# A change to a kernel

A Trainium2 kernel in raw Bass. Each change is traced through the code before it is run; then its result is given, and at the end why.

## The inputs

From the reference program:

~~~python
kernel_name = 'mk_macaron_d4_jaxref_r8_46a4c3'
~~~

The reference program's inputs, by name, type and shape:

~~~text
L0_attn_x: float32 [2, 1024, 128]
L0_attn_log_A: float32 [128]
L0_attn_B_w: float32 [128, 128]
L0_attn_B_b: float32 [128]
L0_attn_C_w: float32 [128, 128]
L0_attn_C_b: float32 [128]
L0_ffn_cn_w1: float32 [128, 128]
L0_ffn_cn_b1: float32 [128]
L0_ffn_cn_w2: float32 [128, 64]
L0_ffn_cn_b2: float32 [64]
L0_ffn_cn_w3: float32 [64, 32]
L0_ffn_cn_b3: float32 [32]
L0_ffn_cn_w4: float32 [32, 1]
L0_ffn_cn_b4: float32 [1]
L0_ffn_gc_w1: float32 [128, 64]
L0_ffn_gc_b1: float32 [64]
L0_ffn_gc_w2: float32 [64, 32]
L0_ffn_gc_b2: float32 [32]
L0_ffn_gc_w3: float32 [32, 1]
L0_ffn_gc_b3: float32 [1]
L0_ffn_adaptive_range: float32 [1]
L1_attn_Wq: float32 [128, 128]
L1_attn_bq: float32 [128]
L1_attn_Wk: float32 [128, 128]
L1_attn_bk: float32 [128]
L1_attn_Wv: float32 [128, 128]
L1_attn_bv: float32 [128]
L1_attn_Wo: float32 [128, 128]
L1_attn_bo: float32 [128]
L1_ffn_router_w: float32 [128, 8]
L1_ffn_up_w: float32 [7, 128, 512]
L1_ffn_gate_w: float32 [7, 128, 512]
L1_ffn_down_w: float32 [7, 512, 128]
L1_ffn_shared_up_w: float32 [128, 512]
L1_ffn_shared_gate_w: float32 [128, 512]
L1_ffn_shared_down_w: float32 [512, 128]
L2_attn_norm_w: float32 [128]
L2_attn_norm_b: float32 [128]
L2_attn_qkv_w: float32 [384, 128]
L2_attn_qkv_b: float32 [384]
L2_attn_proj_w: float32 [128, 128]
L2_attn_proj_b: float32 [128]
L2_ffn_w1_w: float32 [512, 128]
L2_ffn_w1_s: float32 [512]
L2_ffn_w2_w: float32 [512, 128]
L2_ffn_w2_s: float32 [512]
L2_ffn_h1_w: float32 [512, 512]
L2_ffn_h1_s: float32 [512]
L2_ffn_h2_w: float32 [512, 512]
L2_ffn_h2_s: float32 [512]
L2_ffn_w3_w: float32 [128, 512]
L2_ffn_w3_s: float32 [128]
L3_attn_norm1_w: float32 [128]
L3_attn_norm2_w: float32 [128]
L3_attn_g_wq: float32 [128, 128]
L3_attn_g_kv_down: float32 [128, 32]
L3_attn_g_k_up: float32 [32, 32]
L3_attn_g_v_up: float32 [32, 32]
L3_attn_g_wo: float32 [128, 128]
L3_attn_l_wq: float32 [128, 128]
L3_attn_l_wk: float32 [128, 32]
L3_attn_l_wv: float32 [128, 32]
L3_attn_l_wo: float32 [128, 128]
L3_ffn_Wg: float32 [128, 32]
L3_ffn_W1: float32 [32, 128, 64]
L3_ffn_W2: float32 [32, 64, 128]
L3_ffn_W3: float32 [32, 128, 64]
L3_ffn_Ws1: float32 [128, 128]
L3_ffn_Ws2: float32 [128, 128]
L3_ffn_Ws3: float32 [128, 128]
~~~

## The kernel

This version passes the check below. Parts that the changes do not touch are left out, as marked.

~~~python
from contextlib import ExitStack
import numpy as np
import concourse.bass as bass
from concourse import mybir
ALU = mybir.AluOpType
ACT = mybir.ActivationFunctionType
AX = mybir.AxisListType
F32 = mybir.dt.float32
BF16 = mybir.dt.bfloat16
U16 = mybir.dt.uint16
I32 = mybir.dt.int32
P = 128
D = 128
NB, T = 2, 1024
N = NB * T
NT = N // P
CH = 512
NC = N // CH
TPC = CH // P
LN_EPS = 1e-5
PLACES = (0, 2, 1, 3)
def columns(widths):
    at, out = 0, {}
    for name, w in widths:
        out[name] = (at, w)
        at += w
    return out, at
ROW = D + 1
L0_COLS, L0_W = columns([
    ("cn_w1", 128), ("cn_w2", 64), ("cn_w3", 128), ("cn_w4", 128), ("gc_w1", 64), ("gc_w2", 32), ("gc_w3", 128),
    ("cn_b1", 1), ("cn_b2", 1), ("cn_b3", 1), ("cn_b4", 1), ("gc_b1", 1), ("gc_b2", 1), ("gc_b3", 1),
# ... lines 32 to 38 stand in the diff
L3_COLS, L3_W = columns([
    ("router", 32), ("g_q", 128), ("g_qr", 128), ("g_down", 32), ("g_k", 32), ("g_krv", 64), ("g_o", 128), ("l_qkv", 352), ("l_o", 128),
    ("gcos", 64), ("gsin", 64), ("lcos", 64), ("lsin", 64), ("norm1", 1), ("norm2", 1)])
L2_COLS, L2_W = columns([
    ("w1T", 512), ("w2T", 512), ("h1T", 2048), ("h2T", 2048), ("w3T", 512), ("s3", 128), ("s1", 4), ("s2", 4), ("sh1", 4), ("sh2", 4)])
CONST_COLS, CONST_W = columns([("ident", 128), ("twist", 128), ("first8", 8), ("earlier", 128), ("ones", 128), ("block_start", NT + 8)])
class Steps:
    def __init__(self, eng, sem):
        self.eng, self.sem, self.n = eng, sem, 0
# ... lines 48 to 55 left out
class Core:
    def __init__(self, nc, ctx):
        self.nc, self.ctx = nc, ctx
# ... lines 59 to 61 left out
        self.xn = self.xn_row[:, :, 0:D]
        self.xnT = self.sb(ctx, "xnT", [P, N])
# ... lines 64 to 66 left out
        self.zero = self.sb(ctx, "zero", [P, 8 * ROW])
# ... lines 68 to 72 left out
        self.psum = ctx.enter_context(nc.psum_tensor("psum", [P, 8, CH], F32))
    def sb(self, ctx, name, shape, dt=F32):
        return ctx.enter_context(self.nc.sbuf_tensor(name, shape, dt))
    def weight_sem(self, ctx, name):
        s = ctx.enter_context(self.nc.semaphore(name))
        self.first_stage_sem = s.num + 1
        return s
    def sem(self, ctx, name):
        s = self.nc.alloc_semaphore(name, num=self.first_stage_sem + len(self.stage_sems))
        self.stage_sems.append(s)
        return s
# ... lines 84 to 91 left out
    def c(self, name):
        a, w = CONST_COLS[name]
        return self.const[:, a:a + w]
class LayerNorm:
    BANKS = (6, 7)
    def __init__(self, core, ctx, tag, banks=BANKS, ahead=0, call=None):
        self.k = core
        self.call = call
        self.banks = banks
# ... lines 101 to 106 left out
        self.turned = core.sem(ctx, tag + "turned")
        self.xnT_ready = core.sem(ctx, tag + "xnT_ready")
# ... lines 109 to 118 left out
    def statistics(self, v, c):
# ... lines 120 to 128 left out
    def normalise(self, v, c):
        k = self.k
        v.wait_ge(self.var_ready, TPC * (c + 1 - self.ahead))
        v.wait_ge(self.rstd_ready, c + 1 - self.ahead)
        for t in range(TPC * c, TPC * (c + 1)):
            v.tensor_scalar(k.xn[:, t, :], k.x[:, t, :], k.meanvar[:, t, 0:1], k.rstd[:, t:t + 1],
                            ALU.subtract, ALU.mult).then_inc(self.xn_ready, 1)
    def vector(self, v):
        self.statistics(v, self.ahead)
        for c in range(self.ahead, NC):
            if c + 1 < NC:
                self.statistics(v, c + 1)
            self.normalise(v, c)
    def pool(self, g):
        k = self.k
        for c in range(self.ahead, NC):
            a, b = TPC * c, TPC * (c + 1)
            g.wait_ge(self.var_ready, b - TPC * self.ahead)
            g.tensor_scalar(k.rstd[:, a:b], k.meanvar[:, a:b, 1], LN_EPS, None, ALU.add).then_inc(self.eps_added, 1)
            g.wait_ge(self.eps_added, c + 1 - self.ahead)
            g.tensor_tensor(k.rstd[:, a:b], k.rstd[:, a:b], k.mhalf[:, a:b], ALU.pow).then_inc(self.rstd_ready, 1)
    def tensor(self, pe, c):
        k = self.k
        if c >= 2:
            pe.wait_ge(self.xnT_ready, c - 1)
# ... lines 154 to 165 stand in the diff
        if rms_eps:
            self.square = core.sb(ctx, tag + "square", [P, NT])
            self.square_step = core.sem(ctx, tag + "square_step")
        self.stat_step = core.sem(ctx, tag + "stat_step")
        self.var_ready = core.sem(ctx, tag + "var_ready")
# ... lines 171 to 173 left out
    def statistics(self, v, c):
# ... lines 175 to 183 left out
    def normalise(self, v, c):
# ... lines 185 to 208 left out
class FrontNorm:
    def __init__(self, core, ctx, tag, on_scalar=False, places=PLACES):
# ... lines 211 to 221 left out
        self.turned = core.sem(ctx, tag + "turned")
        self.xnT_ready = core.sem(ctx, tag + "xnT_ready")
    def tiles(self, p):
        return range(TPC * self.places[p], TPC * (self.places[p] + 1))
    def statistics(self, v, p):
        k = self.k
        for t in self.tiles(p):
            v.bn_stats(k.stats[:, t, :], k.x[:, t, :]).then_inc(self.stat_step, 1)
        for i, t in enumerate(self.tiles(p)):
            v.wait_ge(self.stat_step, TPC * p + i + 1)
            v.bn_aggr(k.meanvar[:, t, :], k.stats[:, t, :]).then_inc(self.var_ready, 1)
# ... lines 233 to 246 left out
    def vector(self, v, p):
        k = self.k
        v.wait_ge(self.var_ready, TPC * (p + 1))
        v.wait_ge(self.rstd_ready, p + 1)
        for t in self.tiles(p):
            v.tensor_scalar(k.xn[:, t, :], k.x[:, t, :], k.meanvar[:, t, 0:1], k.rstd[:, t:t + 1],
                            ALU.subtract, ALU.mult).then_inc(self.xn_ready, 1)
    def scalar(self, act, p):
        k = self.k
        act.wait_ge(self.rstd_ready, p + 1)
        for t in self.tiles(p):
            act.activation(k.xn[:, t, :], k.x[:, t, :], ACT.Identity, bias=self.minus[:, t:t + 1],
                           scale=k.rstd[:, t:t + 1]).then_inc(self.xn_ready, 1)
    def turn(self, pe, p, bank):
        k = self.k
        for i, t in enumerate(self.tiles(p)):
            pe.wait_ge(self.xn_ready, TPC * p + i + 1)
            ins = pe.transpose(k.psum[:, bank, i * P:(i + 1) * P], k.xn[:, t, :], k.c("ident"))
        ins.then_inc(self.turned, 1)
# ... lines 266 to 286 left out
def later_loads(core, sp, dram, loads, sorted_x, routed_y, cleared, shared_load):
    for tile, name, sem in loads:
        sp.dma_start(tile, dram[name]).then_inc(sem, 16)
    tile, src, sem = shared_load
    sp.dma_start(tile, src).then_inc(sem, 16)
    sp.wait_ge(core.zero_set, 1)
    for call in range(2):
        for rows in (sorted_x[call], routed_y[call][0:sorted_x[call].shape[0], :]):
            K, W = rows.shape[0] // (8 * P), 8 * rows.shape[1]
            zeros = core.zero[:, 0:W].unsqueeze(1).broadcast_to([P, K, W])
            sp.dma_start(rows.rearrange("(k p r) w -> p k (r w)", p=P, r=8), zeros).then_inc(cleared, 16)
def front_stage(core, w0, w0_in, w0_rest, first, later, tag):
# ... lines 299 to 306 left out
    HALF = P // 2
    def w(name, rows=P):
        a, n = L0_COLS[name]
        return w0[0:rows, a:a + n]
    with ExitStack() as ctx:
        norms = [FrontNorm(core, ctx, f"{tag}n{k}_", on_scalar=k in (1, 2)) for k in range(3)]
# ... lines 313 to 329 left out
        table = core.sb(ctx, tag + "table", [P, 1])
# ... lines 331 to 392 left out
        def _(v):
# ... lines 394 to 430 left out
            def product(cyc, p):
                v.wait_ge(gate_ready, cyc * NC + p + 1)
                v.scalar_tensor_tensor(prod[:, p, :], gate[:, p, :], slope[:, 0:1], halves[:, p, :], ALU.mult, ALU.mult).then_inc(prod_ready, 1)
# ... lines 434 to 780 left out
def top1_stage(core, ahead, w1, w1_in, dram_experts, shared, shared_in, sorted_x, routed_y, cleared, scattered, returned, call, tag, later=False):
# ... lines 782 to 785 left out
    BLOCKS = (N + (E - 1) * (P - 1)) // P
# ... lines 787 to 794 left out
        ln = LayerNorm(core, ctx, tag, ahead=ahead)
# ... lines 796 to 800 left out
        total = core.sb(ctx, tag + "total", [P, NT])
# ... lines 802 to 809 left out
        table = core.sb(ctx, tag + "table", [P, BLOCKS], I32)
# ... lines 811 to 828 left out
        table_ready = core.sem(ctx, tag + "table_ready")
# ... lines 830 to 953 left out
            def turn(k):
                pe.wait_ge(rows_in[group_of[k]], 16)
                if k:
                    pe.wait_ge(rowsT_ready, k)
                pe.transpose(core.psum[:, TURN, 0:P], rows[:, k, 0:D], core.c("ident")).then_inc(turn_pe, 1)
# ... lines 959 to 1047 left out
            s.chain(v.tensor_tensor_scan(flat(ends), core.c("ones"), flat(taken), 0.0, ALU.mult, ALU.add))
# ... lines 1049 to 1108 left out
def mlp_stage(core, w2, w2_in, tag, ahead, norms, call=None):
    nc = core.nc
    HT = 4
    HALF = HT // 2
# ... lines 1113 to 1118 left out
    def w(name, j=0):
        a, n = L2_COLS[name]
        return w2[:, a + j * P:a + (j + 1) * P] if n > HT else w2[:, a + j:a + j + 1]
# ... lines 1122 to 1125 left out
    with ExitStack() as ctx:
        ln = LayerNorm(core, ctx, tag, ahead=ahead, call=call)
# ... lines 1128 to 1243 left out
            def product(u, bank, j, lhs, rhs, first, last):
                for k in range(HALF):
                    ins = pe.matmul(core.psum[:, bank + j, :], lhs[:, k, j * P:(j + 1) * P], rhs(k), start=first and k == 0, stop=last and k == HALF - 1, skip_group_check=True)
                ins.then_inc(product_pe, 1)
# ... lines 1248 to 1305 left out
        def _(v):
# ... lines 1307 to 1312 left out
            def part(u, t, k):
                left, right = ((source(u, k, 1), source(u, k, 0)), (source(u, HALF + k, 1), apart[:, T1, k, :]),
                               (source(u, HALF + k, 1), source(u, k, 1)), (source(u, HALF + k, 0), apart[:, T2, k, :]))[t]
                if t in (T2, T4):
                    v.wait_ge(apart_ready, parted(u, T1 if t == T2 else T2, k))
                if u:
                    v.wait_ge(product_pe, multiplied(u - 1, (P5, P6, P7, P4)[t], 1))
                v.tensor_tensor(apart[:, t, k, :], left, right, ALU.subtract).then_inc(apart_ready, 1)
# ... lines 1321 to 1394 left out
class Norm:
    BANKS = (6, 7)
    def __init__(self, core, ctx, tag, src, dst, rms=False, eps=LN_EPS, ahead=0, grow=None):
        self.ahead, self.grow = ahead, grow
        self.k, self.src, self.dst, self.rms, self.eps = core, src, dst, rms, eps
# ... lines 1400 to 1405 left out
        self.turned = core.sem(ctx, tag + "turned")
        self.xnT_ready = core.sem(ctx, tag + "xnT_ready")
    def statistics(self, v, c):
        k = self.k
        tiles = range(TPC * c, TPC * (c + 1))
        for t in tiles:
            v.bn_stats(k.stats[:, t, :], self.src[:, t, :]).then_inc(self.stat_step, 1)
        for t in tiles:
            v.wait_ge(self.stat_step, t + 1 - TPC * self.ahead)
            v.bn_aggr(k.meanvar[:, t, :], k.stats[:, t, :]).then_inc(self.var_ready, 1)
    def normalise(self, v, c):
# ... lines 1417 to 1426 left out
    def vector(self, v):
        self.statistics(v, self.ahead)
        for c in range(self.ahead, NC):
            if c + 1 < NC:
                self.statistics(v, c + 1)
            self.normalise(v, c)
# ... lines 1433 to 1457 left out
    def scalar(self, act, c, gain=1.0, bias=0.0):
        k = self.k
        act.wait_ge(self.turned, c + 1)
        act.activation(k.xnT[:, c * CH:(c + 1) * CH], k.psum[:, self.BANKS[c % 2], :], ACT.Identity, bias=bias, scale=gain).then_inc(self.xnT_ready, 1)
class Stacks:
    PARTS = 3
    GUARDS = slice(96, 96 + PARTS)
    def __init__(self, core, ctx, tag, sems, scratch, rows, key_shape, ring, ahead, pair=1):
# ... lines 1466 to 1486 left out
    def spill(self, sp, c, part_ready, first=(0, 0)):
        parts = self.PARTS
        b, at = divmod(c * CH, T)
# ... lines 1490 to 1494 left out
        if odd == self.pair - 1:
            sp.wait_ge(part_ready[1], parts * (step - first[1] + 1))
            rows = self.parts[1].shape[0] // self.pair
            for k in range(self.pair):
                b, at = divmod((step * self.pair + k) * CH, T)
# ... lines 1500 to 1503 left out
        sem = self.stack_in[slot]
# ... lines 1505 to 1517 left out
class LastSplit:
    def __init__(self, core, ctx, tag, stacks, rest):
        self.stacks, self.parts, self.rest, self.spilled = stacks, stacks.parts, rest, stacks.spilled
        self.steps = (NC - 1, NC // stacks.pair - 1)
        self.part_ready = [core.sem(ctx, f"{tag}part_ready{i}") for i in range(2)]
        self.rest_ready = [core.sem(ctx, f"{tag}rest_ready{i}") for i in range(2)]
# ... lines 1524 to 1532 left out
    def vector(self, v, p):
        for i, step in enumerate(self.steps):
            v.wait_ge(self.part_ready[i], p)
            if p > 1:
                v.wait_ge(self.rest_ready[i], p - 1)
            v.tensor_tensor(self.rest[i], self.stacks.last[i] if p == 1 else self.rest[i], self.parts[i][:, p - 1, step % 2, :],
                            ALU.subtract).then_inc(self.rest_ready[i], 1)
    def read(self, pe):
        for i in range(2):
            pe.wait_ge(self.rest_ready[i], 1)
    def sync(self, sp):
        self.stacks.spill(sp, NC - 1, self.part_ready, first=(NC - 1, NC // self.stacks.pair - 1))
class Split:
    PARTS = 3
    def __init__(self, core, ctx, tag, rows, stacks):
        self.k, self.rows, self.scratch, self.stacks = core, rows, stacks.scratch, stacks
        self.parts, self.spilled, self.pair = stacks.parts, stacks.spilled, stacks.pair
        self.rest = [core.sb(ctx, f"{tag}rest{i}", [r, CH]) for i, r in enumerate(rows)]
        self.heads_pe = [core.sem(ctx, f"{tag}heads_pe{i}") for i in range(2)]
        self.part_ready = [core.sem(ctx, f"{tag}part_ready{i}") for i in range(2)]
        self.rest_ready = [core.sem(ctx, f"{tag}rest_ready{i}") for i in range(2)]
# ... lines 1554 to 1556 left out
    def left(self, step, p):
        return (self.PARTS - 1) * step + p
# ... lines 1559 to 1567 left out
    def vector_part(self, v, step, p, i, source):
        v.wait_ge(self.part_ready[i], self.parted(step, p - 1))
        if p > 1:
            v.wait_ge(self.rest_ready[i], self.left(step, p - 1))
        elif step:
            v.wait_ge(self.rest_ready[i], self.left(step - 1, self.PARTS - 1))
        v.tensor_tensor(self.rest[i][:, :], source if p == 1 else self.rest[i][:, :], self.parts[i][:, p - 1, step % 2, :],
                        ALU.subtract).then_inc(self.rest_ready[i], 1)
    def read(self, pe, step, i):
        pe.wait_ge(self.rest_ready[i], self.left(step, 1))
        pe.wait_ge(self.part_ready[i], self.parted(step, 0))
# ... lines 1579 to 1588 left out
class BankSplit:
    PARTS = 3
    def __init__(self, core, ctx, tag, banks, stacks):
        self.k, self.banks, self.stacks = core, banks, stacks
        self.parts, self.spilled, self.pair = stacks.parts, stacks.spilled, stacks.pair
        self.minus = core.sb(ctx, tag + "minus", [P, P], BF16)
        self.minus_ready = core.sem(ctx, tag + "minus_ready")
        self.heads_pe = [core.sem(ctx, f"{tag}heads_pe{i}") for i in range(2)]
# ... lines 1597 to 1599 left out
    def pool(self, g):
        g.tensor_scalar(self.minus[:, :], self.k.c("ident"), -1.0, None, ALU.mult).then_inc(self.minus_ready, 1)
    def part(self, act, step, p, i):
        if p == 0:
            act.wait_ge(self.heads_pe[i], step + 1)
            if step >= 2:
                act.wait_ge(self.spilled[i][step % 2], 16 * (self.PARTS, self.pair)[i] * (step // 2))
        else:
            act.wait_ge(self.rest_pe[i], (self.PARTS - 1) * step + p)
        act.activation(self.parts[i][:, p, step % 2, :], self.banks[i][step % 2], ACT.Copy).then_inc(self.part_ready[i], 1)
    def subtract(self, pe, step, p, i):
        n = self.banks[i][step % 2].shape[0]
        pe.wait_ge(self.part_ready[i], self.PARTS * step + p)
        pe.matmul(self.banks[i][step % 2], self.minus[0:n, 0:n], self.parts[i][:, p - 1, step % 2, :], start=False, stop=True,
                  skip_group_check=True).then_inc(self.rest_pe[i], 1)
    def read(self, pe, step, i):
        pe.wait_ge(self.part_ready[i], self.PARTS * (step + 1))
    def sync_all(self, sp):
        half = NC // NB
        self.stacks.blank(sp, self.k.zero, self.blanked)
        for c in range(half):
            self.stacks.spill(sp, c, self.part_ready)
        self.stacks.landed(sp, half)
        self.stacks.load(sp, 0)
        for c in range(half, NC - 1):
            self.stacks.spill(sp, c, self.part_ready)
# ... lines 1626 to 1754 stand in the diff
SCALE = HD ** -0.5
GPB = HEADS // GROUP
GROUPS = NB * GPB
HALVES = T // CH
KPH = KT // HALVES
def causal_blocks():
    out = []
    for half in range(HALVES):
        for kt in range(KPH * (half + 1)):
            at = max(half * CH, kt * P)
            wide = (half + 1) * CH - at
            out.append((half, kt, at, wide, kt // KPH == half))
    return out
# ... lines 1768 to 1774 stand in the diff
    ROWS = GUARDS.start
    G = GROUP
    RING = 3
    STACK = (HALVES + PARTS) * 16
    PROBS = 4
    LAG = 2
    SLOTS = 3
    MAX_BANK = (3, 4, 5)
    O_BANK = (6, 7)
    CHAIN = G * KPH
    blocks = causal_blocks()
    BLOCKS = len(blocks)
    units = []
    first_unit = []
    for b, (half, kt, at, wide, diagonal) in enumerate(blocks):
# ... lines 1790 to 1832 left out
    with ExitStack() as ctx:
# ... lines 1834 to 1840 left out
        bias = core.sb(ctx, tag + "bias", [P, D])
        left = core.sb(ctx, tag + "left", [CHAIN, HALVES, P])
        rest = core.sb(ctx, tag + "rest", [CHAIN, 2, P])
# ... lines 1844 to 1877 left out
        def _(sp):
# ... lines 1879 to 1888 left out
            stacks.landed(sp, NC)
            for n in range(1, GROUPS):
                if RING <= n + 1 < GROUPS:
                    sp.wait_ge(score_pe, (n - 1) * UNITS)
# ... lines 1893 to 1898 stand in the diff
            s.chain(g.memset(vslot[:, :, :, :, :], 0.0))
            s.chain(g.memset(vslot[:, :, :, :, HD:HD + 1], 1.0))
            def values_in(n):
                if n >= 2:
                    g.wait_ge(pv_pe, (n - 1) * BLOCKS)
                a = n % GPB * G * HD
                src = v_all[:, n // GPB * KT:(n // GPB + 1) * KT, a:a + G * HD].rearrange("p k (h d) -> p k h d", d=HD)
                g.tensor_copy(vslot[:, n % 2, :, :, 0:HD], src).then_inc(vslot_ready, 1)
            def split(n, half, item):
# ... lines 1908 to 1911 left out
                part = left[:, half, :]
                for p in range(PARTS):
                    g.tensor_copy(most_parts[:, half, p, :], part).then_inc(split_step, 1)
                    if p < PARTS - 1:
                        g.wait_ge(split_step, done + 2 * p + 1)
                        g.tensor_tensor(rest[:, p, :], part, most_parts[:, half, p, :], ALU.subtract).then_inc(split_step, 1)
                        g.wait_ge(split_step, done + 2 * p + 2)
                        part = rest[:, p, :]
            def mask_probs(n, b):
                g.wait_ge(probs_ready, n * UNITS + first_unit[b + 1])
                part = probs[:, (n * BLOCKS + b) % PROBS, :, 0:P]
                g.affine_select(part, part, pattern=[[0, G], [1, P]], compare_op=ALU.is_ge, fill=0.0, base=0, channel_multiplier=-1).then_inc(masked, 1)
            values_in(0)
            g.wait_ge(bias_ready, 1)
            for c in range(NC):
                tiles = slice(TPC * c, TPC * (c + 1))
                g.tensor_tensor(out[:, tiles, :], out[:, tiles, :], bias[:, :].unsqueeze(1).broadcast_to([P, TPC, D]), ALU.add).then_inc(bias_added, 1)
# ... lines 1929 to 1942 left out
        def _(pe):
            pe.wait_ge(masks_in, 16)
            pe.wait_ge(w_out_in, 16)
            pe.matmul(core.psum[:, O_BANK[1], 0:D], b_out[0], b_out[1], start=True, stop=True).then_inc(bias_pe, 1)
# ... lines 1947 to 1950 left out
            def max_unit(i, n, unit):
                qt, lo, hi, h0, heads = unit
# ... lines 1953 to 1955 left out
                last = hi == (qt + 1) * P
# ... lines 1957 to 1975 left out
            def scores(n, u):
                b, h0, heads = units[u]
                half, kt, at, wide, diagonal = blocks[b]
# ... lines 1979 to 1991 left out
            def values(n, b):
                half, kt, at, wide, diagonal = blocks[b]
# ... lines 1994 to 2013 left out
            def turn(n, half):
                pe.wait_ge(o_copied, 2 * n + half + 1)
                for t in range(KPH):
                    ins = pe.transpose(core.psum[:, O_BANK[half], t * P:(t + 1) * P], o[:, half, t * P:(t + 1) * P], core.c("ident"))
                ins.then_inc(o_turned, 1)
# ... lines 2019 to 2055 left out
        def _(act):
            def exps(n, u):
                b, h0, heads = units[u]
                half, kt, at, wide, diagonal = blocks[b]
# ... lines 2060 to 2094 left out
        def _(v):
            def max_unit(i, n, unit):
                qt, lo, hi, h0, heads = unit
# ... lines 2098 to 2115 left out
            def normalise(n, half):
                v.wait_ge(o_turned, 2 * n + half + 1)
                turned = core.psum[:, O_BANK[half], :].rearrange("p (t h f) -> p t h f", h=G, f=32)
# ... lines 2119 to 2156 left out
def attend_causal_stage(core, masks, masks_in, v_all, stacks, w_out, w_out_in, out, tag, norms):
    nc = core.nc
    PARTS = Split.PARTS
    ROWS = PARTS ** 2 * HD
    G = GROUP
    RING = 3
    STACK = (HALVES + PARTS) * 16
    PROBS = 4
    LAG = 2
    SLOTS = 3
    O_BANK = (6, 7)
    blocks = causal_blocks()
    BLOCKS = len(blocks)
    units = []
    first_unit = []
    for b, (half, kt, at, wide, diagonal) in enumerate(blocks):
# ... lines 2173 to 2184 left out
    with ExitStack() as ctx:
# ... lines 2186 to 2243 left out
        def _(pe):
            pe.wait_ge(w_out_in, 16)
            def scores(n, u):
                b, h0, heads = units[u]
# ... lines 2248 to 2281 left out
            def turn(n, half):
                pe.wait_ge(o_copied, 2 * n + half + 1)
                for t in range(KPH):
                    ins = pe.transpose(core.psum[:, O_BANK[half], t * P:(t + 1) * P], o[:, half, t * P:(t + 1) * P], core.c("ident"))
                ins.then_inc(o_turned, 1)
# ... lines 2287 to 2409 left out
def attend_band_stage(core, masks, masks_in, v_all, stacks, window, w_out, w_out_in, out, also, tag):
    nc = core.nc
    PARTS = Split.PARTS
    ROWS = PARTS ** 2 * HD
    G = GROUP
    RING = 4
    STACK = (HALVES + PARTS) * 16
    PROBS = 4
    LAG = 2
    SLOTS = 3
    O_BANK = 6
    WIDE = P + window
# ... lines 2422 to 2509 left out
            def turn(n, half):
                pe.wait_ge(o_copied, 2 * n + half + 1)
                for t in range(KPH):
                    ins = pe.transpose(core.psum[:, O_BANK + half, t * P:(t + 1) * P], o[:, half, t * P:(t + 1) * P], core.c("ident"))
                ins.then_inc(o_turned, 1)
# ... lines 2515 to 2609 left out
def channels_stage(core, w4, w4_in, xr, tag, norms):
    nc = core.nc
    SCALE = 1.0 / T ** 0.5
    KT = T // P
    S_BANK, M_BANK = (4, 5), (6, 7)
    def w(name, rows=P):
        a, n = L2A_COLS[name]
        return w4[0:rows, a:a + n]
    with ExitStack() as ctx:
        last = LayerNorm(core, ctx, tag + "x_", ahead=NC - 1)
        ln = Norm(core, ctx, tag, core.xn, xr, ahead=NC - 1)
        qk = core.sb(ctx, tag + "qk", [P, NT, 2, D])
# ... lines 2622 to 2625 left out
        total = core.sb(ctx, tag + "total", [P, NB])
        qk_pe = core.sem(ctx, tag + "qk_pe")
        qk_ready = core.sem(ctx, tag + "qk_ready")
        v_pe = core.sem(ctx, tag + "v_pe")
        v_ready = core.sem(ctx, tag + "v_ready")
# ... lines 2631 to 2720 left out
                v.tensor_tensor(qk[:, t, :, :].rearrange("p i d -> p (i d)"), core.psum[:, t % 2, 0:2 * D], w("qk_b"), ALU.add).then_inc(qk_ready, 1)
# ... lines 2722 to 2740 left out
def top4_stage(core, ahead, w5, w5_in, dram_experts, dram_factor, tag):
# ... lines 2742 to 2744 left out
    HALF = P // 2
# ... lines 2746 to 2749 left out
    SLOTS, FACTORS, PRODS, HIDS = 6, 3, LAG + 2, 2
# ... lines 2751 to 2757 left out
    with ExitStack() as ctx:
        ln = LayerNorm(core, ctx, tag, banks=(0, 1), ahead=ahead)
# ... lines 2760 to 2767 left out
        top = core.sb(ctx, tag + "top", [P, NT, 8])
        total = core.sb(ctx, tag + "total", [P, NT])
        places = core.sb(ctx, tag + "places", [P, NT])
        factor = core.sb(ctx, tag + "factor", [P, NT, E])
        before = core.sb(ctx, tag + "before", [P, P])
        turned = core.sb(ctx, tag + "turned", [P, NC, P])
        spread = core.sb(ctx, tag + "spread", [P, FACTORS, N])
# ... lines 2775 to 2891 left out
            def turn():
                pe.wait_ge(factor_ready, 1)
                pe.wait_ge(ranks_read, 1)
                for c in range(NC):
                    ins = pe.transpose(core.psum[:, TURNED, c * P:(c + 1) * P], factor[:, TPC * c:TPC * (c + 1), :].rearrange("p t e -> p (t e)"), core.c("ident"))
                ins.then_inc(turn_pe, 1)
# ... lines 2898 to 2958 left out
        def _(v):
# ... lines 2960 to 2968 left out
            for t in range(NT):
                last = s.did(v.max(top[:, t, :], lp[:, t, :]))
# ... lines 2971 to 3023 left out
def gqa_project_stage(core, w5, w5_in, v_all, stacks, xr, kind, tag):
# ... lines 3025 to 3027 left out
    QK = D + KV * HD
    VW = KV * HD
    LATENT = 32
    def w(name, rows=P):
        a, n = L3_COLS[name]
        return w5[0:rows, a:a + n]
    with ExitStack() as ctx:
# ... lines 3035 to 3041 left out
        PAIR = stacks.pair
        TILES = T // P
        HN = QK // HD
        WIDE = 2 * QK + VW
        sp_ = BankSplit(core, ctx, tag, [[core.psum[0:n, bank, :] for bank in banks] for n, banks in ((D, (4, 6)), (PAIR * VW, (5, 7)))], stacks)
        stacks.last = [sp_.banks[0][(NC - 1) % 2], sp_.banks[1][(NC // PAIR - 1) % 2]]
        turn_by = core.sb(ctx, tag + "turn_by", [P, 2, TILES, HD * GROUP])
        table = core.sb(ctx, tag + "table", [P, TILES, 2, QK])
        both = core.sb(ctx, tag + "both", [P, TPC, 2, QK])
        heads = core.sb(ctx, tag + "heads", [P, NC, TPC, QK])
# ... lines 3052 to 3057 left out
        table_ready = core.sem(ctx, tag + "table_ready")
        qkv_pe = core.sem(ctx, tag + "qkv_pe")
        v_ready = core.sem(ctx, tag + "v_ready")
# ... lines 3061 to 3096 left out
        def _(pe):
# ... lines 3098 to 3131 left out
            def subtract(c, p):
                sp_.subtract(pe, c, p, 0)
                step, odd = divmod(c, PAIR)
                if odd == PAIR - 1:
                    sp_.subtract(pe, step, p, 1)
# ... lines 3137 to 3158 left out
        def _(act):
            act.wait_ge(w5_in, 16)
            gain = w("norm1" if kind == "g" else "norm2")
            def values(k):
                t = 2 * k
                act.wait_ge(turned_by, k + 1)
                bank = QKV_BANK[t % TPC]
                act.activation(v_all[:, t:t + 2, :], core.psum[:, bank:bank + 2, 2 * QK:WIDE], ACT.Copy).then_inc(v_ready, 1)
            def part(c, p):
                sp_.part(act, c, p, 0)
                step, odd = divmod(c, PAIR)
                if odd == PAIR - 1:
                    sp_.part(act, step, p, 1)
# ... lines 3172 to 3225 left out
        def _(v):
# ... lines 3227 to 3229 left out
            def products(c, k):
# ... lines 3231 to 3235 left out
                at = t % TILES
                v.tensor_tensor(both[:, 2 * k:2 * k + 2, :, :].rearrange("p t f q -> p t (f q)"), core.psum[:, bank:bank + 2, 0:2 * QK],
                                table[:, at:at + 2, :, :].rearrange("p t f q -> p t (f q)"), ALU.mult).then_inc(turned_by, 1)
# ... lines 3239 to 3243 left out
            def join(c):
                v.wait_ge(turned_by, PAIRS * (c + 1))
                v.tensor_tensor(heads[:, c, :, :], both[:, :, 0, :], both[:, :, 1, :], ALU.add).then_inc(summed, 1)
# ... lines 3247 to 3250 left out
            def scale(c):
# ... lines 3252 to 3257 left out
                v.tensor_tensor(h4, h4, per_head(root[:, :, :]).unsqueeze(2).broadcast_to([P, TPC * HN // GROUP, HD, GROUP]), ALU.mult).then_inc(heads_ready, 1)
# ... lines 3259 to 3274 left out
def store_stage(core, dram_out, loads):
    nc = core.nc
    with ExitStack() as ctx:
# ... lines 3278 to 3280 left out
        def _(sp):
            sp.dma_start(dram_out.rearrange("(t p) d -> p t d", p=P), core.x[:, :, :]).then_inc(stored, 16)
            sp.wait_ge(stored, 16)
            for _, _, sem in loads:
                sp.wait_ge(sem, 16)
def build(nc, dram, dram_out):
    with ExitStack() as ctx:
        core = Core(nc, ctx)
        w0 = core.sb(ctx, "w0", [P, L0_W])
        w1 = core.sb(ctx, "w1", [P, 8])
        w2 = core.sb(ctx, "w2", [P, L2_W])
        w3 = core.sb(ctx, "w3", [P, L1_W])
        w4 = core.sb(ctx, "w4", [P, L2A_W])
        w5 = core.sb(ctx, "w5", [P, L3_W])
# ... lines 3295 to 3304 stand in the diff
        sems = {tag: Stacks.semaphores(core, tag, ring) for tag, ring in (("a1_", 3), ("ga_", 3), ("la_", 4))}
        def part(tile, cols):
            def of(name, rows=P):
                a, n = cols[name]
                return tile[0:rows, a:a + n]
            return of
        w3_, w5_ = part(w3, L1_COLS), part(w5, L3_COLS)
        BLOCKS = N // P + 6
        sorted_x = [nc.dram_tensor(f"sorted_x{call}", ((BLOCKS + 2) * P, ROW), F32, kind="Internal").ap() for call in range(2)]
        routed_y = [nc.dram_tensor(f"routed_y{call}", (N + P + BLOCKS * P, D), F32, kind="Internal").ap() for call in range(2)]
        cleared = core.weight_sem(ctx, "cleared")
        core.routed_in = [core.weight_sem(ctx, f"routed_in{c}") for c in range(NC)]
        core.x_in = [core.weight_sem(ctx, f"x_in{c}") for c in range(NC)]
        core.ident_in = core.weight_sem(ctx, "ident_in")
        core.const_in = core.weight_sem(ctx, "const_in")
        w0_rest = core.weight_sem(ctx, "w0_rest")
        shared_in = core.weight_sem(ctx, "shared_in")
        core.doubled = core.weight_sem(ctx, "doubled")
        core.zero_set = core.weight_sem(ctx, "zero_set")
        core.mhalf_set = core.weight_sem(ctx, "mhalf_set")
        core.numbered = core.weight_sem(ctx, "numbered")
        def only(tag):
            return lambda ctx: [Ahead(core, ctx, tag, core.x, core.xn)]
        with ExitStack() as mctx:
            shared = core.sb(mctx, "m_shared", [P, 3 * 512])
            shared_load = (shared[:, :], dram["experts1"][7].rearrange("p j d -> p (j d)"), shared_in)
            front_stage(core, w0, w0_in, w0_rest, lambda sp: first_loads(core, sp, dram, w0, w0_in, w0_rest),
                        lambda sp: later_loads(core, sp, dram, loads, sorted_x, routed_y, cleared, shared_load), "c_")
            top1_stage(core, 2, w1, w1_in, dram["experts1"], shared, shared_in, sorted_x[0], routed_y[0], cleared, scattered, returned, 0, "m1_")
# ... lines 3334 to 3341 stand in the diff
            def both(ctx):
                first = Ahead(core, ctx, "f1_n_", core.x, core.xn)
                return [first, Ahead(core, ctx, "f1_r_", core.xn, xr, first)]
            mlp_stage(core, w2, w2_in, "f1_", 0, both, call=1)
            channels_stage(core, w4, w4_in, xr, "h_", only("h_n_"))
        mlp_stage(core, w2, w2_in, "f2_", 1, only("f2_n_"))
        factors = nc.dram_tensor("factors", (32, N), F32, kind="Internal").ap()
        top4_stage(core, NC - 1, w5, w5_in, dram["experts3"], factors, "t1_")
        xr = core.sb(ctx, "gl_xr", [P, NT, D])
        def mean_square(ctx):
            return Ahead(core, ctx, "ga_n_", core.xn, xr, rms_eps=RMS_EPS)
        for kind in "gl":
            with ExitStack() as actx:
                v_all = core.sb(actx, kind + "_v_all", [P, NT, 32])
                tag, ring = (("ga_", 3), ("la_", 4))[kind == "l"]
                stacks = Stacks(core, actx, tag, sems[tag], scratch3, (P, 2 * 4 * HD), [T], ring, 1, pair=2)
# ... lines 3358 to 3364 left out
def packed(cols, width, parts):
    out = np.zeros((P, width), np.float32)
    for name, a in parts.items():
        at, w = cols[name]
# ... lines 3369 to 3374 left out
    return np.ascontiguousarray(constants, dtype=np.float32).view(np.uint16)[:, 1::2]
def laid_out(i):
# ... lines 3377 to 3379 left out
    for dst, src, sign in ((0, 2, 1), (1, 3, -1), (2, 0, -1), (3, 1, 1)):
# ... lines 3381 to 3403 left out
    def half_turned(wT):
        return np.roll(wT.reshape(-1, HEADS, HD), HD // 2, axis=2).reshape(wT.shape)
    def rope_tables(base, interleaved):
        f32 = np.float32
        inv = f32(1.0) / np.power(f32(base), np.arange(0, HD, 2, dtype=f32) / f32(HD))
        angle = np.arange(T, dtype=f32)[:, None] * inv[None, :].astype(f32)
        cos, sin = np.cos(angle), np.sin(angle)
        if interleaved:
            both = [np.stack(z, axis=-1).reshape(T, HD) for z in ((cos, cos), (-sin, sin))]
        else:
            both = [np.concatenate(z, axis=-1) for z in ((cos, cos), (-sin, sin))]
        return [z.reshape(T // P, P, HD).transpose(1, 0, 2).reshape(P, -1) for z in both]
    cos, sin = rope_tables(10000.0, False)
    def grouped(w):
        return w.reshape(w.shape[0], -1, GROUP, HD).swapaxes(2, 3).reshape(w.shape)
    wq, wk, wv, wo = (i[f"L1_attn_W{n}"].T for n in "qkvo")
# ... lines 3420 to 3427 stand in the diff
        "ident": eye, "future_key": np.where(f[:, :P] > p, NEVER, 0), "past_query": np.where(f[:, :P] < p, NEVER, 0),
        "band": np.where((f >= p) & (f - p < 32), 0, NEVER)}))
    a["ones"] = bfloat16_bits(np.ones((Split.PARTS, T)))
    def tiles(wT):
        return wT.reshape(-1, P, wT.shape[1]).transpose(1, 0, 2).reshape(P, -1)
    E3 = 32
    cols = lambda z: z.reshape(E3 // 2, 2, P, 64).transpose(0, 2, 1, 3).reshape(E3 // 2, P, P)
    pairs = np.stack([cols(i["L3_ffn_W1"]), cols(i["L3_ffn_W3"]), i["L3_ffn_W2"].reshape(E3 // 2, P, D)], axis=2)
    shared = np.stack([i["L3_ffn_Ws1"], i["L3_ffn_Ws3"], i["L3_ffn_Ws2"]], axis=1)[None]
    a["experts3"] = np.concatenate([pairs, shared])
    e, col = np.arange(3 * E3)[:, None] % E3, np.arange(E3 // 2 * P)[None, :]
    a["select"] = bfloat16_bits(e == 2 * (col // P) + col % P // 64)
    def turned(z):
# ... lines 3441 to 3459 left out
def kernel(**inputs):
# ... lines 3461 to 3464 left out
    dram = {k[:-5]: nc.dram_tensor(k, v.shape, mybir.dt.from_np(v.dtype), kind="ExternalInput").ap() for k, v in arrays.items()}
# ... lines 3466 to 3469 left out
~~~

## The check

Each version is built for the chip and then run in the instruction-level simulator with its race detector on. The run must end, and the outputs must be finite and agree with the reference within bounds. A version can fail by a data race, a semaphore race, a deadlock, NaN or inf, wrong values, a read of memory that it has not written, or a refusal by the build. The simulator fills memory that was never written with NaN and refuses most reads of bytes that still belong to an earlier tile.

## Change 1, to the kernel above

~~~diff
--- before.py
+++ after.py
@@ -32,7 +32,7 @@
     ("range", 1), ("B_wT", 128), ("C_wT", 128), ("C_b", 128), ("log_A", 1), ("B_b", 1)])
 L0_FIRST = L0_COLS["B_wT"][0]
 L1_COLS, L1_W = columns([
-    ("qk", 512), ("v", 128), ("qk_b", 512), ("v_b", 128), ("o", 128), ("o_b", 128), ("ones", 128), ("cos", 64), ("sin", 64)])
+    ("qk", 512), ("v", 128), ("v_b", 128), ("o", 128), ("o_b", 128), ("ones", 128)])
 MASK_COLS, MASK_W = columns([("ident", 128), ("future_key", 128), ("past_query", 128), ("band", 160)])
 L2A_COLS, L2A_W = columns([
     ("qkT", 256), ("vT", 128), ("projT", 128), ("qk_b", 256), ("proj_b", 128), ("v_b", 1), ("norm_w", 1), ("norm_b", 1)])
@@ -154,12 +154,12 @@
         for t in range(TPC):
             if c >= self.ahead:
                 pe.wait_ge(self.xn_ready, TPC * (c - self.ahead) + t + 1)
-            ins = pe.transpose(k.psum[:, self.banks[c % 2], t * P:(t + 1) * P], k.xn[:, TPC * c + t, :], k.c("ident"))
+            ins = pe.transpose(k.psum[:, self.banks[c % len(self.banks)], t * P:(t + 1) * P], k.xn[:, TPC * c + t, :], k.c("ident"))
         ins.then_inc(self.turned, 1)
     def scalar(self, act, c):
         k = self.k
         act.wait_ge(self.turned, c + 1)
-        act.activation(k.xnT[:, c * CH:(c + 1) * CH], k.psum[:, self.banks[c % 2], :], ACT.Copy).then_inc(self.xnT_ready, 1)
+        act.activation(k.xnT[:, c * CH:(c + 1) * CH], k.psum[:, self.banks[c % len(self.banks)], :], ACT.Copy).then_inc(self.xnT_ready, 1)
 class Ahead:
     def __init__(self, core, ctx, tag, src, dst, behind=None, rms_eps=None):
         self.k, self.src, self.dst, self.behind, self.rms_eps = core, src, dst, behind, rms_eps
@@ -1626,129 +1626,130 @@
         sp.wait_ge(self.blanked, 2 * 16)
 HEADS, HD = 16, 8
 GROUP = 4
-def rope_project_stage(core, w3, w3_in, v_all, stacks, tag):
+def rope_project_stage(core, w3, w3_in, rope, rope_in, v_all, stacks, tag):
     nc = core.nc
-    TILES = T // P
     Q, K = range(2)
+    V_BANK, NORM_BANK, TOTAL_BANK = 4, 5, (6, 7)
+    ORDER = ((Q, 0), (Q, 1), (K, 0), (K, 1))
+    TABLE = 2 * T
     def w(name, rows=P):
         a, n = L1_COLS[name]
         return w3[0:rows, a:a + n]
     with ExitStack() as ctx:
-        ln = LayerNorm(core, ctx, tag)
-        sp_ = Split(core, ctx, tag, (P, P), stacks)
-        wide = core.sb(ctx, tag + "wide", [P, 2, TILES, P])
-        table = core.sb(ctx, tag + "table", [P, 2, T])
-        bias = core.sb(ctx, tag + "bias", [P, 4])
+        ln = LayerNorm(core, ctx, tag, banks=(NORM_BANK, V_BANK, NORM_BANK, NORM_BANK))
+        totals = [core.psum[:, bank, :] for bank in TOTAL_BANK]
+        sp_ = BankSplit(core, ctx, tag, [[t, t] for t in totals], stacks)
         cosed = core.sb(ctx, tag + "cosed", [P, 2, CH])
         sined = core.sb(ctx, tag + "sined", [P, 2, CH])
-        heads = core.sb(ctx, tag + "heads", [P, 2, 2, CH])
-        wide_ready = core.sem(ctx, tag + "wide_ready")
-        table_pe = core.sem(ctx, tag + "table_pe")
-        table_ready = core.sem(ctx, tag + "table_ready")
+        seeded = core.sem(ctx, tag + "seeded")
         qk_pe = core.sem(ctx, tag + "qk_pe")
         v_pe = core.sem(ctx, tag + "v_pe")
         qk_read = core.sem(ctx, tag + "qk_read")
         v_ready = core.sem(ctx, tag + "v_ready")
         block = core.block(ctx)
-        V_BANK, BIAS_BANK = (4, 5), 5
-        ORDER = ((Q, 0), (Q, 1), (K, 0), (K, 1))
         def qk_bank(i, turned):
             return 2 * turned + i
+        def total_of(c, i):
+            return core.xnT[:, i * CH:(i + 1) * CH] if c == NC - 1 else totals[i]
+        stacks.last = [total_of(NC - 1, i) for i in range(2)]
         @block.gpsimd
         def _(g):
+            sp_.pool(g)
             ln.pool(g)
         @block.sync
         def _(sp):
             sp_.sync_all(sp)
         @block.tensor
         def _(pe):
+            def product(c, n):
+                i, turned = ORDER[n]
+                pe.wait_ge(ln.xnT_ready, c + 1)
+                if c:
+                    pe.wait_ge(qk_read, 4 * (c - 1) + n + 1)
+                at = qk_bank(i, turned) * P
+                pe.matmul(core.psum[:, qk_bank(i, turned), :], w("qk")[:, at:at + P], core.xnT[:, c * CH:(c + 1) * CH],
+                          start=True, stop=True).then_inc(qk_pe, 1)
+            def values(c):
+                pe.wait_ge(ln.xnT_ready, 2 if c == 0 else c + 1)
+                if c:
+                    pe.wait_ge(v_ready, c)
+                for t in range(TPC):
+                    ins = pe.matmul(core.psum[:, V_BANK, t * P:(t + 1) * P], core.xnT[:, c * CH + t * P:c * CH + (t + 1) * P], w("v"), start=True, stop=True)
+                ins.then_inc(v_pe, 1)
+            for i in range(2):
+                pe.matmul(totals[i], core.zero[0:1, 0:P], core.zero[0:1, 0:CH], start=True, stop=True).then_inc(seeded, 1)
             pe.wait_ge(w3_in, 16)
-            for i in range(4):
-                pe.transpose(core.psum[:, BIAS_BANK, i * P:(i + 1) * P], w("qk_b")[:, i * P:(i + 1) * P], core.c("ident"))
-            pe.wait_ge(wide_ready, 2 * GROUP)
-            for f in range(2):
-                for k in range(TILES):
-                    ins = pe.transpose(core.psum[:, 2 * f + k // TPC, k % TPC * P:(k % TPC + 1) * P], wide[:, f, k, :], core.c("ident"))
-            ins.then_inc(table_pe, 1)
-            for c in range(NC):
-                ln.tensor(pe, c)
-            pe.wait_ge(table_ready, 2)
-            for c in range(NC):
-                pe.wait_ge(ln.xnT_ready, c + 1)
-                for n, (i, turned) in enumerate(ORDER):
-                    if c:
-                        pe.wait_ge(qk_read, 4 * (c - 1) + n + 1)
-                    block_of = 2 * turned + i
-                    pe.matmul(core.psum[:, qk_bank(i, turned), :], w("qk")[:, block_of * P:(block_of + 1) * P], core.xnT[:, c * CH:(c + 1) * CH],
-                              start=True, stop=True).then_inc(qk_pe, 1)
-                if c >= 2:
-                    pe.wait_ge(v_ready, c - 1)
-                for t in range(TPC):
-                    ins = pe.matmul(core.psum[:, V_BANK[c % 2], t * P:(t + 1) * P], core.xnT[:, c * CH + t * P:c * CH + (t + 1) * P], w("v"), start=True, stop=True)
-                ins.then_inc(v_pe, 1)
-        def sources(c):
-            if c == NC - 1:
-                return [core.xnT[:, i * CH:(i + 1) * CH] for i in range(2)]
-            return [heads[:, c % 2, i, :] for i in range(2)]
-        stacks.last = sources(NC - 1)
+            ln.tensor(pe, 0)
+            ln.tensor(pe, 1)
+            for n in range(4):
+                product(0, n)
+            ln.tensor(pe, 2)
+            values(0)
+            pe.wait_ge(ln.xnT_ready, NC - 1)
+            ln.tensor(pe, 3)
+            pe.wait_ge(sp_.minus_ready, 1)
+            for c in range(1, NC):
+                product(c, 0)
+                product(c, 1)
+                product(c, 2)
+                sp_.subtract(pe, c - 1, 1, Q)
+                product(c, 3)
+                sp_.subtract(pe, c - 1, 1, K)
+                sp_.subtract(pe, c - 1, 2, Q)
+                values(c)
+                sp_.subtract(pe, c - 1, 2, K)
         @block.scalar
         def _(act):
-            act.wait_ge(w3_in, 16)
-            for f, name in enumerate(("cos", "sin")):
-                for g in range(GROUP):
-                    dst = wide[:, f, :, g * GROUP * HD:(g + 1) * GROUP * HD].rearrange("p k (d h) -> p k d h", h=GROUP)
-                    src = w(name).rearrange("p (k d) -> p k d", d=HD).unsqueeze(3).broadcast_to([P, TILES, HD, GROUP])
-                    act.activation(dst, src, ACT.Copy).then_inc(wide_ready, 1)
-            ln.scalar(act, 0)
-            act.wait_ge(table_pe, 1)
-            act.activation(table[:, :, :].rearrange("p f t -> p (f t)"), core.psum[:, 0:4, :].rearrange("p b t -> p (b t)"), ACT.Copy).then_inc(table_ready, 1)
-            act.activation(bias[:, :], core.psum[:, BIAS_BANK, :].rearrange("p (i q) -> p i q", q=P)[:, :, 0], ACT.Copy).then_inc(table_ready, 1)
-            for c in range(1, NC):
+            for c in range(NC):
                 ln.scalar(act, c)
-            for c in range(NC):
-                if c:
-                    for p in range(1, Split.PARTS):
-                        for i in range(2):
-                            sp_.scalar_part(act, c - 1, p, i, None)
-                if c < NC - 1:
-                    for i in range(2):
-                        sp_.scalar_part(act, c, 0, i, sources(c)[i])
+            for c in range(NC - 1):
+                for p in range(BankSplit.PARTS):
+                    for i in (Q, K):
+                        sp_.part(act, c, p, i)
         @block.vector
         def _(v):
-            v.wait_ge(w3_in, 16)
-            ln.vector(v)
-            v.wait_ge(table_ready, 2)
             def turn(c, n):
                 i, turned = ORDER[n]
                 v.wait_ge(qk_pe, 4 * c + n + 1)
                 if c:
                     v.wait_ge(sp_.heads_pe[i], c)
                 at = c * CH % T
-                v.scalar_tensor_tensor((cosed, sined)[turned][:, i, :], core.psum[:, qk_bank(i, turned), :], bias[:, 2 * turned + i:2 * turned + i + 1],
-                                       table[:, turned, at:at + CH], ALU.add, ALU.mult).then_inc(qk_read, 1)
+                column = TABLE + qk_bank(i, turned)
+                v.scalar_tensor_tensor((cosed, sined)[turned][:, i, :], core.psum[:, qk_bank(i, turned), :], rope[:, column:column + 1],
+                                       rope[:, turned * T + at:turned * T + at + CH], ALU.add, ALU.mult).then_inc(qk_read, 1)
             def total(c, i):
                 v.wait_ge(qk_read, 4 * c + 2 * i + 2)
-                if c >= 2:
-                    v.wait_ge(sp_.rest_ready[i], sp_.left(c - 2, 1))
-                v.tensor_tensor(sources(c)[i], cosed[:, i, :], sined[:, i, :], ALU.add).then_inc(sp_.heads_pe[i], 1)
+                if c == 0:
+                    v.wait_ge(seeded, i + 1)
+                elif c < NC - 1:
+                    sp_.read(v, c - 1, i)
+                v.tensor_tensor(total_of(c, i), cosed[:, i, :], sined[:, i, :], ALU.add).then_inc(sp_.heads_pe[i], 1)
             def values(c):
                 v.wait_ge(v_pe, c + 1)
                 dst = v_all[:, TPC * c:TPC * (c + 1), :]
-                src = core.psum[:, V_BANK[c % 2], :].rearrange("p (t d) -> p t d", d=D)
+                src = core.psum[:, V_BANK, :].rearrange("p (t d) -> p t d", d=D)
                 v.tensor_tensor(dst, src, w("v_b").unsqueeze(1).broadcast_to([P, TPC, D]), ALU.add).then_inc(v_ready, 1)
-            def rest(c, p, i):
-                if c >= 0:
-                    sp_.vector_part(v, c, p, i, sources(c)[i])
-            for c in range(NC):
-                turn(c, 0)
-                rest(c - 1, 1, Q)
-                turn(c, 1)
-                rest(c - 1, 1, K)
+            ln.statistics(v, 0)
+            ln.statistics(v, 1)
+            ln.statistics(v, 2)
+            ln.normalise(v, 0)
+            ln.normalise(v, 1)
+            ln.statistics(v, 3)
+            ln.normalise(v, 2)
+            v.wait_ge(w3_in, 16)
+            v.wait_ge(rope_in, 16)
+            turn(0, 0)
+            turn(0, 1)
+            ln.normalise(v, 3)
+            turn(0, 2)
+            turn(0, 3)
+            total(0, Q)
+            total(0, K)
+            values(0)
+            for c in range(1, NC):
+                for n in range(4):
+                    turn(c, n)
                 total(c, Q)
-                turn(c, 2)
-                rest(c - 1, 2, Q)
-                turn(c, 3)
-                rest(c - 1, 2, K)
                 total(c, K)
                 values(c)
 KT = T // P
@@ -1768,7 +1769,7 @@
 def heads_of(wide):
     n = 1 if 2 * wide > CH else CH // wide
     return n
-def attend_guarded_stage(core, masks, masks_in, v_all, stacks, ones, w_out, w_out_in, b_out, out, tag, norms):
+def attend_guarded_stage(core, late_load, masks, masks_in, v_all, stacks, ones, w_out, w_out_in, b_out, out, tag, norms):
     nc = core.nc
     PARTS = Split.PARTS
     GUARDS = Stacks.GUARDS
@@ -1893,6 +1894,8 @@
                     stacks.load(sp, n + 1)
                 maximum(n, 0)
                 maximum(n, 1)
+            tile, src, sem = late_load
+            sp.dma_start(tile, src).then_inc(sem, 16)
         @block.gpsimd
         def _(g):
             s = Steps(g, set_up)
@@ -3295,10 +3298,12 @@
         masks = core.sb(ctx, "masks", [P, MASK_W], BF16)
         w0_in, w1_in, w2_in, w3_in, w4_in, w5_in, masks_in = (
             core.weight_sem(ctx, f"{n}_in") for n in ("w0", "w1", "w2", "w3", "w4", "w5", "masks"))
+        rope_in = core.weight_sem(ctx, "rope_in")
         scattered = core.weight_sem(ctx, "scattered")
         returned = core.weight_sem(ctx, "returned")
+        rope = w2[:, 0:2 * T + 4]
         loads = [(w1[:, :], "w1", w1_in), (w3[:, :], "w3", w3_in), (masks[:, :].bitcast(U16), "masks", masks_in),
-                 (w2[:, :], "w2", w2_in), (w4[:, :], "w4", w4_in), (w5[:, :], "w5", w5_in)]
+                 (rope, "rope", rope_in), (w4[:, :], "w4", w4_in), (w5[:, :], "w5", w5_in)]
         scratch = [nc.dram_tensor("scratch_q", (NB, HALVES, GPB * HD, Split.PARTS, GROUP * CH), BF16, kind="Internal").ap(),
                    nc.dram_tensor("scratch_k", (Split.PARTS, NB, P, T), BF16, kind="Internal").ap()]
         scratch3 = [scratch[0], nc.dram_tensor("scratch_k3", (Split.PARTS, NB, 4 * HD, T), BF16, kind="Internal").ap()]
@@ -3334,8 +3339,8 @@
             with ExitStack() as actx:
                 v_all = core.sb(actx, "a1_v_all", [P, NT, D])
                 stacks = Stacks(core, actx, "a1_", sems["a1_"], scratch, (P, P), [GROUP, T], 3, 1)
-                rope_project_stage(core, w3, w3_in, v_all, stacks, "p1_")
-                attend_guarded_stage(core, masks, masks_in, v_all, stacks, dram["ones"], w3_("o"), w3_in, (w3_("ones", 1), w3_("o_b", 1)), core.x, "a1_", only("a1_n_"))
+                rope_project_stage(core, w3, w3_in, rope, rope_in, v_all, stacks, "p1_")
+                attend_guarded_stage(core, (w2[:, :], dram["w2"], w2_in), masks, masks_in, v_all, stacks, dram["ones"], w3_("o"), w3_in, (w3_("ones", 1), w3_("o_b", 1)), core.x, "a1_", only("a1_n_"))
             top1_stage(core, NC - 1, w1, w1_in, dram["experts1"], shared, shared_in, sorted_x[1], routed_y[1], cleared, scattered, returned, 1, "m2_", later=True)
         with ExitStack() as xctx:
             xr = core.sb(xctx, "h_xr", [P, NT, D])
@@ -3420,8 +3425,10 @@
     bq, bk = i["L1_attn_bq"][None], i["L1_attn_bk"][None]
     a["w3"] = packed(L1_COLS, L1_W, {
         "qk": np.concatenate([grouped(z) for z in (wq, wk, half_turned(wq), half_turned(wk))], axis=1),
-        "qk_b": np.concatenate([grouped(z)[0] for z in (bq, bk, half_turned(bq), half_turned(bk))]),
-        "v": wv, "v_b": i["L1_attn_bv"], "o": wo, "o_b": i["L1_attn_bo"][None], "ones": np.ones((1, P), np.float32), "cos": cos, "sin": sin})
+        "v": wv, "v_b": i["L1_attn_bv"], "o": wo, "o_b": i["L1_attn_bo"][None], "ones": np.ones((1, P), np.float32)})
+    lane = np.arange(P) % (GROUP * HD) // GROUP
+    spread = [z.reshape(P, T // P, HD)[:, :, lane].transpose(2, 1, 0).reshape(P, T) for z in (cos, sin)]
+    a["rope"] = np.ascontiguousarray(np.concatenate(spread + [grouped(z).T for z in (bq, bk, half_turned(bq), half_turned(bk))], axis=1), dtype=np.float32)
     p, f = np.arange(P)[:, None], np.arange(P + 32)[None, :]
     NEVER = -1e30
     a["masks"] = bfloat16_bits(packed(MASK_COLS, MASK_W, {
~~~

### Trace

1. Hunks in diff order.
- L1_COLS drops `qk_b`, `cos` and `sin`, so w3 becomes 1152 columns wide.
- LayerNorm indexes its banks by `c % len(self.banks)`.
- `rope_project_stage` is rewritten. Products use banks 0-3, values bank 4, norm banks (5,4,5,5) and totals 6 and 7. It uses BankSplit instead of Split, a new `seeded` semaphore, and an external `rope` table.
- `attend_guarded_stage` gains `late_load`, issued at the end of its sync stream.
- `build` adds `rope_in`, aliases `rope = w2[:, 0:2*T+4]`, and replaces the early w2 load.
- `laid_out` builds `a["rope"]`.

2. Are all uses of the removed columns gone? The printed w3 users are `w("qk")`, `w("v")`, `w("v_b")`, `w3_("o")`, `w3_("ones", 1)` and `w3_("o_b", 1)`. All are still in L1_COLS. LayerNorm with two banks gives the same index as before, so (6,7) and (0,1) users are unaffected.

3. Rope data.
- `cos` is [128, 64]. It is reshaped to (128, 8, 8) and indexed by `lane` to give (128, 8, 128); transpose(2,1,0) then gives row q, column k*128+p, which is token order.
- `grouped` places column g*32 + d*4 + h, so d = q % 32 // 4, which is `lane`.
- The biases are [1,128] transposed to [128,1], in the order q, k, turned q, turned k. `TABLE + 2*turned + i` picks columns 2048 to 2051 in that order.
- The width 2052 equals the slice of w2, and w2 has 512+512+2048+2048+512+128+16 = 5776 columns. The table is fp32. The signs stay in the sin table. Values match the removed on-chip construction.

4. Norm banks, NC=4. Chunk 0 uses bank 5 and chunk 1 uses bank 4. Chunk 2 uses bank 5 and `ln.tensor` waits for `xnT_ready` 1, so the chunk 0 copy is over. Chunk 3 also uses bank 5, and its built-in wait is only 2, while chunk 2 was copied at 3. Is that a conflict? The added `pe.wait_ge(ln.xnT_ready, NC - 1)` waits for 3 before `ln.tensor(pe, 3)`. That closes it. Values(0) writes bank 4 after `xnT_ready` 2, so chunk 1's copy has ended. Values(c) later waits for `v_ready` c, which covers the single buffer.

5. Startup order for deadlock.
- Vector does statistics 0-2, normalise 0 and 1, statistics 3, normalise 2, turn(0,0), turn(0,1), then normalise 3.
- PE does turns 0 and 1, products (0,0..3), turn 2 (xn 12), values(0), then turn 3 (xn 16).
- The vector turns need `qk_pe` 1 and 2, which PE reaches from `xnT_ready` 1 without needing normalise 3.
- Scalar does its four copies in the same order. Pool's rstd for chunk 3 needs only `var_ready` 16, issued before normalise 2. No circle.

6. The totals in PSUM. Vector writes do not set written bits, so does `subtract` with start=False overwrite? The Trainium skill's PSUM page says a matmul without first_mm adds where the bit is set and that vector writes leave bits alone. The seed matmuls, `core.zero[0:1, 0:P]` by `core.zero[0:1, 0:CH]` with start=True, cover all 128 partitions and 512 columns of banks 6 and 7 and set every bit. No later start=True touches these banks in this stage: products are in 0-3, values in 4, norm transposes in 4 and 5. The subtraction therefore adds -part to the total. `zero` has 1032 columns, so the slice fits, and it was set for the earlier clearing DMAs.

7. Seed against the first total: total(0,Q) waits for `seeded` 1 and total(0,K) for 2. Ordered. The vector write is fp32 from two SBUF inputs that both start at partition 0, a legal form.

8. BankSplit counts, step 0. part(0,0,Q) waits for heads_pe 1. subtract(0,1) waits for part_ready 1 and makes rest_pe 1; part p=1 waits for 1 and makes part_ready 2; subtract(0,2) waits for 2 and makes rest_pe 2; part p=2 waits for 2 and makes part_ready 3. total(1,i) calls `sp_.read(v, 0, i)`, a wait for 3, so it overwrites the bank only after the last read. Step 2: part waits for heads_pe 3, subtracts wait for 7 and 8, rest_pe ends at 6, and part p=2 waits for 2*2+2=6. Agreement throughout.

9. Middle trip c=2 for a circle. PE runs products 0-2 (qk_read 5, 6, 7, from turns of trip 1), then subtract(1,1,Q), needing part(1,0,Q), which needs total(1,Q). That total waits for part_ready[Q] 3, from subtract(0,2,Q) in PE trip 1. total(1,K) needs subtract(0,2,K), which is after values(1) on PE. values(1) waits for `v_ready` 1, given by vector values(0) before trip 1. Vector then runs values(1) on v_pe 2. Scalar's order Q, K per part matches PE's order of subtractions. Progress holds. On c=3 PE also ends with subtract(2,2,K) and nothing waits for a fourth split here.

10. Other overwrites. `cosed` and `sined` for c are protected by `heads_pe[i]` c, and the totals wait for qk_read 4c+2 and 4c+4. The bf16 parts slot at step 2 waits for spilled 16*3 and 16*pair (pair 1); PE's read of that slot lies behind rest_pe of step 0, waited for by the scalar itself. Part of spill's DMA count stands in left-out lines, but its key half loops over `self.pair`, agreeing with 16*1.

11. Last chunk: total(3,i) writes xnT columns 0-511 and 512-1023. Readers were the products and values of chunks 0 and 1. qk_read 14 implies qk_pe 14, and the TensorE page says matmuls complete in program order, so those readers finished. `stacks.last` names the same xnT slices as the former code, and LastSplit starts at step 3, slot 1, unchanged.

12. Does `sync_all` suit these stacks? BankSplit's spills steps 0-1, loads group 0, then spills step 2, and waits for blanked 32. `stacks.blank` is not printed; the Split version is not printed either. Scalar does steps 0-2 only, as three spills need. Nothing visible disagrees.

13. The alias of w2. The rope DMA goes out with the early loads and vector waits for `rope_in` 16. The only readers are the vector turns in the p1_ stage. The late w2 DMA is issued in the next stage's sync stream, after group loads that depend on that stage's own work. w2's first real reader is `mlp_stage` f1_, after the attention and second top1. `w2_in` receives exactly one 16, and `rope_in` takes its place in the store's final waits. The ordering between blocks is in `core.block`, left out; even so, the late DMA sits behind score_pe waits, and those scores need the last chunk's heads, produced by total(3,i) after the final rope reads.

14. Space and semaphores: `wide`, `table`, `heads` and `rest` go, only 256 bytes of `minus` come, so SBUF shrinks. One weight semaphore is added, and this stage drops one on balance. The largest stage's count is not printed.

15. Weighing: no fault is found. The riskiest accesses are the accumulating subtractions on vector-written banks, closed by the seed matmuls and `v.wait_ge(seeded, i + 1)`, and the third use of bank 5, closed by the wait for NC - 1. The residue is in unseen lines: the blanking count, the block boundary and the semaphore ceiling. The forecast is that the version passes.

Verdict before the run: it passes the check (chance of passing: 86 in 100).

### Result

The version passed the check.

## Why change 1 passed

A near version was refused by the build:

~~~text
AssertionError: ran out of SBUF while allocating tensor a1_rest (dt.float32[16, 2, 128]); need 1024B, have 160B (base=229184, top=229344)
  line 3473, in kernel: build(nc, dram, out.rearrange("b t d -> (b t) d"))
  line 3342, in build: attend_guarded_stage(core, masks, masks_in, v_all, stacks, dram["ones"], w3_("o"), w3_in, (w3_("ones", 1), w3_("o_b", 1)), core.x, "a1_", only("a1_n_"))
  line 1844, in attend_guarded_stage: rest = core.sb(ctx, tag + "rest", [CHAIN, 2, P])
  line 75, in sb: return ctx.enter_context(self.nc.sbuf_tensor(name, shape, dt))
~~~

From that version to this one (the hunks that bear on the fault; one other is left out):

~~~diff
--- before.py
+++ after.py
@@ -1895,4 +1895,6 @@
                 maximum(n, 0)
                 maximum(n, 1)
+            tile, src, sem = late_load
+            sp.dma_start(tile, src).then_inc(sem, 16)
         @block.gpsimd
         def _(g):
@@ -3300,6 +3302,7 @@
         scattered = core.weight_sem(ctx, "scattered")
         returned = core.weight_sem(ctx, "returned")
+        rope = w2[:, 0:2 * T + 4]
         loads = [(w1[:, :], "w1", w1_in), (w3[:, :], "w3", w3_in), (masks[:, :].bitcast(U16), "masks", masks_in),
-                 (w2[:, :], "w2", w2_in), (w4[:, :], "w4", w4_in), (w5[:, :], "w5", w5_in)]
+                 (rope, "rope", rope_in), (w4[:, :], "w4", w4_in), (w5[:, :], "w5", w5_in)]
         scratch = [nc.dram_tensor("scratch_q", (NB, HALVES, GPB * HD, Split.PARTS, GROUP * CH), BF16, kind="Internal").ap(),
                    nc.dram_tensor("scratch_k", (Split.PARTS, NB, P, T), BF16, kind="Internal").ap()]
@@ -3330,6 +3333,4 @@
         with ExitStack() as mctx:
             shared = core.sb(mctx, "m_shared", [P, 3 * 512])
-            rope = core.sb(mctx, "rope", [P, 2 * T + 4])
-            loads.append((rope[:, :], "rope", rope_in))
             shared_load = (shared[:, :], dram["experts1"][7].rearrange("p j d -> p (j d)"), shared_in)
             front_stage(core, w0, w0_in, w0_rest, lambda sp: first_loads(core, sp, dram, w0, w0_in, w0_rest),
@@ -3340,5 +3341,5 @@
                 stacks = Stacks(core, actx, "a1_", sems["a1_"], scratch, (P, P), [GROUP, T], 3, 1)
                 rope_project_stage(core, w3, w3_in, rope, rope_in, v_all, stacks, "p1_")
-                attend_guarded_stage(core, masks, masks_in, v_all, stacks, dram["ones"], w3_("o"), w3_in, (w3_("ones", 1), w3_("o_b", 1)), core.x, "a1_", only("a1_n_"))
+                attend_guarded_stage(core, (w2[:, :], dram["w2"], w2_in), masks, masks_in, v_all, stacks, dram["ones"], w3_("o"), w3_in, (w3_("ones", 1), w3_("o_b", 1)), core.x, "a1_", only("a1_n_"))
             top1_stage(core, NC - 1, w1, w1_in, dram["experts1"], shared, shared_in, sorted_x[1], routed_y[1], cleared, scattered, returned, 1, "m2_", later=True)
         with ExitStack() as xctx:
~~~

The rotary table takes 2052 fp32 columns, 8208 bytes per partition. This version takes no space for it: `rope = w2[:, 0:2 * T + 4]` lies in the 23104-byte `w2`. The near version's `core.sb(mctx, "rope", [P, 2 * T + 4])` kept those bytes alive through `attend_guarded_stage`, which lies inside the same context. Its build stopped at `a1_rest`: 1024 bytes needed, 160 left, so 864 short. Dropping the allocation covers that shortage, and the pass shows that everything after it fits.

The alias is sound only if the two loads of `w2` are separated. `(rope, "rope", rope_in)` goes early, and vector waits with `v.wait_ge(rope_in, 16)`. The full load is last on sync in the attention stage, behind `stacks.landed(sp, NC)` and `sp.wait_ge(score_pe, (n - 1) * UNITS)`. At n=6 that wait covers groups 0 to 4. Group 4 is in the second batch and needs the chunk 3 heads, made after the last `rope` reads. `w2` is next used in the `f1_` stage, whose wait is not printed.

The deciding rule, that all live tensors must fit in a partition, comes from the message, and the SBUF page also gives a finite size.

The trace in hindsight. The forecast was right. Step 13 decided the alias: early table, late `w2`, and scores between them. Step 14 was correct that SBUF shrinks, but it added up only `rope_project_stage`; it did not say that the tight place is `attend_guarded_stage`, or that a separate table would cost 8208 bytes there. Steps 10, 12, 13 and 14 leaned on left-out lines: the spill count, blanking, the block boundary and the semaphore ceiling. The pass settles these for this build and the simulator; behaviour on the chip was not run.

To carry over. When a precomputed table replaces on-chip work, add its bytes to every stage inside the context that holds it, not only the stage that reads it. If it borrows a weight buffer instead, trace the table's last read to the issue of the real load.
